# Source of the hand-fetched tile's node indices: read from the transposed edge-source array on chip, replacing a host-packed input

A Trainium2 kernel in raw Bass, reviewed for correctness before it was run.

## The reference

~~~python
import numpy as np
import jax
import jax.numpy as jnp
def _softmax(x, axis=-1):
    return jax.nn.softmax(x, axis=axis)
def _gelu(x):
    return jax.nn.gelu(x, approximate=True)
def _silu(x):
    return jax.nn.silu(x)
def _sigmoid(x):
    return jax.nn.sigmoid(x)
def _layernorm(x, axis=-1, eps=1e-05):
    m = jnp.mean(x, axis=axis, keepdims=True)
    v = jnp.var(x, axis=axis, keepdims=True)
    return (x - m) / jnp.sqrt(v + eps)
def _scatter_add(tgt, idx, src, axis=0):
    return tgt.at[idx].add(src)
def _segment_sum(src, seg, n):
    return jax.ops.segment_sum(src, seg, n)
kernel_name = 'mk_gnn_resnorm_d2_gnn_r8_042810'
def setup_inputs(seed: int=0):
    np.random.seed(seed)
    _w = jnp.asarray
    def _rec_inputs():
        import jax
        import jax.numpy as jnp
        _gk = jax.random.key(seed)
        x = -0.0001006 + 1 * jax.random.normal(jax.random.fold_in(_gk, 1), (12500, 96), jnp.float32)
        _s = jax.random.randint(jax.random.fold_in(_gk, 2), (200000,), 0, 12500, jnp.int32)
        _d = jax.random.randint(jax.random.fold_in(_gk, 3), (200000,), 0, 12500, jnp.int32)
        _loop = jnp.arange(12500, dtype=jnp.int32)
        src = jnp.concatenate([_s, _d, _loop])
        dst = jnp.concatenate([_d, _s, _loop])
        _o = jnp.argsort(dst, stable=True)
        src = src[_o]
        dst = dst[_o]
        edge_attr_4 = 0.000714719 + 1.00021 * jax.random.normal(jax.random.fold_in(_gk, 11), (412500, 4), jnp.float32)
        edge_weight1 = 0.000614103 + 0.999867 * jax.random.normal(jax.random.fold_in(_gk, 13), (412500, 1), jnp.float32)
        return (x, src, dst, edge_attr_4, edge_weight1)
    x, src, dst, edge_attr_4, edge_weight1 = _rec_inputs()
    def _L0_gnn_setup():
        import jax, jax.numpy as jnp
        import numpy as np
        N = 6250
        E = 100000
        C = 96
        def _lin_params(key, fan_in, fan_out):
            k1, k2 = jax.random.split(key)
            bound = 1.0 / np.sqrt(fan_in)
            W = jax.random.uniform(k1, (fan_in, fan_out), minval=-bound, maxval=bound, dtype=jnp.float32)
            b = jax.random.uniform(k2, (fan_out,), minval=-bound, maxval=bound, dtype=jnp.float32)
            return (W, b)
        def _gine_conv(x, src, dst, e, W1, b1, W2, b2):
            msg = jax.nn.relu(x[src] + e)
            agg = jax.ops.segment_sum(msg, dst, num_segments=x.shape[0])
            h = x + agg
            h = jax.nn.relu(h @ W1 + b1)
            h = jax.nn.relu(h @ W2 + b2)
            return h
        key = jax.random.key(seed)
        ks = jax.random.split(key, 10)
        x = jax.random.normal(ks[0], (N, C), dtype=jnp.float32)
        edge_index = jax.random.randint(ks[1], (2, E), 0, N, dtype=jnp.int64)
        edge_attr = jax.random.normal(ks[2], (E, 1), dtype=jnp.float32)
        W_l0, b_l0 = _lin_params(ks[3], 1, C)
        W_l1, b_l1 = _lin_params(ks[4], C, C)
        W00, b00 = _lin_params(ks[5], C, C)
        W01, b01 = _lin_params(ks[6], C, C)
        W10, b10 = _lin_params(ks[7], C, C)
        W11, b11 = _lin_params(ks[8], C, C)
        return {'x': x, 'edge_index': edge_index, 'edge_attr': edge_attr, 'W_l0': W_l0, 'b_l0': b_l0, 'W_l1': W_l1, 'b_l1': b_l1, 'W00': W00, 'b00': b00, 'W01': W01, 'b01': b01, 'W10': W10, 'b10': b10, 'W11': W11, 'b11': b11}
    _L0_gnn_all = _L0_gnn_setup()
    _L0_gnn_in = {k: v for k, v in _L0_gnn_all.items() if k in ('W_l0', 'b_l0', 'W_l1', 'b_l1', 'W00', 'b00', 'W01', 'b01', 'W10', 'b10', 'W11', 'b11')}
    del _L0_gnn_all
    def _L1_gnn_setup():
        import jax, jax.numpy as jnp
        import numpy as np
        EPS = 1e-05
        def _mlp(h, W, b, gamma, beta):
            h = jax.nn.relu(h @ W + b)
            mu = jnp.mean(h, axis=0)
            var = jnp.mean(jnp.square(h - mu), axis=0)
            return gamma * (h - mu) * jax.lax.rsqrt(var + EPS) + beta
        key = jax.random.key(seed)
        ks = jax.random.split(key, 10)
        N, E, C_in, C_out, E_dim = (6250, 100000, 96, 96, 4)
        x = jax.random.normal(ks[0], (N, C_in), dtype=jnp.float32)
        edge_index = jax.random.randint(ks[1], (2, E), 0, N, dtype=jnp.int64)
        edge_attr = jax.random.normal(ks[2], (E, E_dim), dtype=jnp.float32)
        s = lambda fan_in: 1.0 / np.sqrt(fan_in)
        W_node = jax.random.uniform(ks[3], (C_in, C_out), jnp.float32, -s(C_in), s(C_in))
        b_node = jnp.zeros((C_out,), jnp.float32)
        g_node = jnp.ones((C_out,), jnp.float32)
        beta_node = jnp.zeros((C_out,), jnp.float32)
        W_edge = jax.random.uniform(ks[4], (E_dim, C_out), jnp.float32, -s(E_dim), s(E_dim))
        b_edge = jnp.zeros((C_out,), jnp.float32)
        g_edge = jnp.ones((C_out,), jnp.float32)
        beta_edge = jnp.zeros((C_out,), jnp.float32)
        M_in = 2 * C_in + C_out
        W_msg = jax.random.uniform(ks[5], (M_in, C_out), jnp.float32, -s(M_in), s(M_in))
        b_msg = jnp.zeros((C_out,), jnp.float32)
        g_msg = jnp.ones((C_out,), jnp.float32)
        beta_msg = jnp.zeros((C_out,), jnp.float32)
        return dict(x=x, edge_index=edge_index, edge_attr=edge_attr, W_node=W_node, b_node=b_node, g_node=g_node, beta_node=beta_node, W_edge=W_edge, b_edge=b_edge, g_edge=g_edge, beta_edge=beta_edge, W_msg=W_msg, b_msg=b_msg, g_msg=g_msg, beta_msg=beta_msg)
    _L1_gnn_all = _L1_gnn_setup()
    _L1_gnn_in = {k: v for k, v in _L1_gnn_all.items() if k in ('W_node', 'b_node', 'g_node', 'beta_node', 'W_edge', 'b_edge', 'g_edge', 'beta_edge', 'W_msg', 'b_msg', 'g_msg', 'beta_msg')}
    del _L1_gnn_all
    return {'x': x, 'src': src, 'dst': dst, 'edge_attr_4': edge_attr_4, 'edge_weight1': edge_weight1, 'L0_gnn_W_l0': _L0_gnn_in['W_l0'], 'L0_gnn_b_l0': _L0_gnn_in['b_l0'], 'L0_gnn_W_l1': _L0_gnn_in['W_l1'], 'L0_gnn_b_l1': _L0_gnn_in['b_l1'], 'L0_gnn_W00': _L0_gnn_in['W00'], 'L0_gnn_b00': _L0_gnn_in['b00'], 'L0_gnn_W01': _L0_gnn_in['W01'], 'L0_gnn_b01': _L0_gnn_in['b01'], 'L0_gnn_W10': _L0_gnn_in['W10'], 'L0_gnn_b10': _L0_gnn_in['b10'], 'L0_gnn_W11': _L0_gnn_in['W11'], 'L0_gnn_b11': _L0_gnn_in['b11'], 'L1_gnn_W_node': _L1_gnn_in['W_node'], 'L1_gnn_b_node': _L1_gnn_in['b_node'], 'L1_gnn_g_node': _L1_gnn_in['g_node'], 'L1_gnn_beta_node': _L1_gnn_in['beta_node'], 'L1_gnn_W_edge': _L1_gnn_in['W_edge'], 'L1_gnn_b_edge': _L1_gnn_in['b_edge'], 'L1_gnn_g_edge': _L1_gnn_in['g_edge'], 'L1_gnn_beta_edge': _L1_gnn_in['beta_edge'], 'L1_gnn_W_msg': _L1_gnn_in['W_msg'], 'L1_gnn_b_msg': _L1_gnn_in['b_msg'], 'L1_gnn_g_msg': _L1_gnn_in['g_msg'], 'L1_gnn_beta_msg': _L1_gnn_in['beta_msg']}
def reference(x, src, dst, edge_attr_4, edge_weight1, L0_gnn_W_l0, L0_gnn_b_l0, L0_gnn_W_l1, L0_gnn_b_l1, L0_gnn_W00, L0_gnn_b00, L0_gnn_W01, L0_gnn_b01, L0_gnn_W10, L0_gnn_b10, L0_gnn_W11, L0_gnn_b11, L1_gnn_W_node, L1_gnn_b_node, L1_gnn_g_node, L1_gnn_beta_node, L1_gnn_W_edge, L1_gnn_b_edge, L1_gnn_g_edge, L1_gnn_beta_edge, L1_gnn_W_msg, L1_gnn_b_msg, L1_gnn_g_msg, L1_gnn_beta_msg):
    import jax
    import jax.numpy as jnp
    def _L0_gnn_ref(x, edge_index, edge_attr, W_l0, b_l0, W_l1, b_l1, W00, b00, W01, b01, W10, b10, W11, b11):
        import jax, jax.numpy as jnp
        import numpy as np
        N = 6250
        E = 100000
        C = 96
        def _lin_params(key, fan_in, fan_out):
            k1, k2 = jax.random.split(key)
            bound = 1.0 / np.sqrt(fan_in)
            W = jax.random.uniform(k1, (fan_in, fan_out), minval=-bound, maxval=bound, dtype=jnp.float32)
            b = jax.random.uniform(k2, (fan_out,), minval=-bound, maxval=bound, dtype=jnp.float32)
            return (W, b)
        def _gine_conv(x, src, dst, e, W1, b1, W2, b2):
            msg = jax.nn.relu(x[src] + e)
            agg = jax.ops.segment_sum(msg, dst, num_segments=x.shape[0])
            h = x + agg
            h = jax.nn.relu(h @ W1 + b1)
            h = jax.nn.relu(h @ W2 + b2)
            return h
        src, dst = (edge_index[0], edge_index[1])
        e = jax.nn.relu(edge_attr @ W_l0 + b_l0) @ W_l1 + b_l1
        h = _gine_conv(x, src, dst, e, W00, b00, W01, b01)
        h = jax.nn.relu(h)
        h = _gine_conv(h, src, dst, e, W10, b10, W11, b11)
        h = jax.nn.relu(h)
        return h
    def _L1_gnn_ref(x, edge_index, edge_attr, W_node, b_node, g_node, beta_node, W_edge, b_edge, g_edge, beta_edge, W_msg, b_msg, g_msg, beta_msg):
        import jax, jax.numpy as jnp
        import numpy as np
        EPS = 1e-05
        def _mlp(h, W, b, gamma, beta):
            h = jax.nn.relu(h @ W + b)
            mu = jnp.mean(h, axis=0)
            var = jnp.mean(jnp.square(h - mu), axis=0)
            return gamma * (h - mu) * jax.lax.rsqrt(var + EPS) + beta
        node_feat = _mlp(x, W_node, b_node, g_node, beta_node)
        edge_feat = _mlp(edge_attr, W_edge, b_edge, g_edge, beta_edge)
        row, col = (edge_index[0], edge_index[1])
        message = jnp.concatenate([x[row], x[col], edge_feat], axis=1)
        message = _mlp(message, W_msg, b_msg, g_msg, beta_msg)
        agg = jax.ops.segment_sum(message, col, num_segments=node_feat.shape[0])
        return agg + node_feat
    edge_index = jnp.stack([src, dst])
    x = _layernorm(x + _L0_gnn_ref(x, edge_index, edge_weight1, L0_gnn_W_l0, L0_gnn_b_l0, L0_gnn_W_l1, L0_gnn_b_l1, L0_gnn_W00, L0_gnn_b00, L0_gnn_W01, L0_gnn_b01, L0_gnn_W10, L0_gnn_b10, L0_gnn_W11, L0_gnn_b11), axis=-1)
    x = _layernorm(x + _L1_gnn_ref(x, edge_index, edge_attr_4, L1_gnn_W_node, L1_gnn_b_node, L1_gnn_g_node, L1_gnn_beta_node, L1_gnn_W_edge, L1_gnn_b_edge, L1_gnn_g_edge, L1_gnn_beta_edge, L1_gnn_W_msg, L1_gnn_b_msg, L1_gnn_g_msg, L1_gnn_beta_msg), axis=-1)
    return x
_drawn_inputs = setup_inputs
def setup_inputs(seed=0):
    import zlib
    import numpy as np
    out = dict(_drawn_inputs(seed))
    spreads = {'L1_gnn_b_node': (0.0, 0.1),
     'L1_gnn_g_node': (1.0, 0.6),
     'L1_gnn_beta_node': (0.0, 0.633),
     'L1_gnn_b_edge': (0.0, 0.1),
     'L1_gnn_g_edge': (1.0, 0.2),
     'L1_gnn_beta_edge': (0.0, 0.1),
     'L1_gnn_b_msg': (0.0, 0.1),
     'L1_gnn_g_msg': (1.0, 0.2),
     'L1_gnn_beta_msg': (0.0, 0.1)}
    factors = {'L0_gnn_b00': 3.708, 'L0_gnn_b10': 8.0, 'L0_gnn_b11': 8.0}
    for name, (base, spread) in spreads.items():
        noise = np.random.default_rng([zlib.crc32(name.encode()), seed]).standard_normal(out[name].shape)
        drawn = base * np.exp(spread * noise) if base else spread * noise
        out[name] = jnp.asarray(drawn.astype(out[name].dtype))
    for name, factor in factors.items():
        out[name] = (out[name] * factor).astype(out[name].dtype)
    return out
~~~

## The kernel before

This version passed the check below.

Parts that the change does not touch are left out, as marked.

~~~python
from contextlib import ExitStack
import concourse.bass as bass
from concourse import mybir
F32 = mybir.dt.float32
BF16 = mybir.dt.bfloat16
I32 = mybir.dt.int32
ALU = mybir.AluOpType
ACT = mybir.ActivationFunctionType
AX_X = mybir.AxisListType.X
P = 128
T = 26
W = 112
R = 32
CH = 4
CHUNKS = [(t, min(CH, T - t)) for t in range(0, T, CH)]
NC_ = len(CHUNKS)
V = 4
U = 2
LEAD = 2
EARLY = 2
NB = 4
Q = V * NC_
QH = U * NC_
NODE_TILES = 2
UN = 10
EPS = 1e-5
# ... lines 27 to 32 left out
GROUPS = [(c, c) for c in range(NC_)]
BATCH = 8
HAND = [(V - 1, 15, ((1, 0, 48), (2, 48, 88), (3, 88, 128)))]
HAND_OF = {"conv0": 1, "conv1": 1, "last": 1}
def hand_rows(tiles, j):
    return [(HAND[h], h, lo, hi) for h in range(tiles) for at, lo, hi in HAND[h][2] if at == j]
def group_tiles(g):
    first, last = GROUPS[g]
    return CHUNKS[first][0], sum(CHUNKS[last])
def pool_tiles(tiles, j, g):
    by_hand = [t for slab, t, _ in HAND[:tiles] if slab == j]
    return [t for t in range(*group_tiles(g)) if t not in by_hand]
def need(eng, sem, count):
# ... lines 46 to 60 left out
class Marks:
# ... lines 62 to 65 left out
    def wait(self, eng, name, i):
        eng.wait_ge(self.sem, len(self.names) * i + self.names.index(name) + 1)
def staged(eng, iters, width, plan, ahead=None, start=None, side=()):
    parts = V // U
# ... lines 70 to 98 left out
def gnn_kernel(nc, a, out):
    NPAD, C = a["x_rows"].shape
    N = a["nodes"]
    E = a["edges"]
    S = slabs_of(E)
    ITERS = S // V
    STEP = NODE_TILES * P
    STEPS = NPAD // STEP
    TILES = NPAD // P
    EPAD = S * T * P
    C1 = C + 1
    D = a["ea_nat"].shape[0]
    KW = a["w_hid0"].shape[0]
    KE = a["w_hid1"].shape[0]
    HEADS = S * NC_
    COLS = EPAD // P
    PAIRS = V // U
    FIRST = ITERS - inner_steps(N, NPAD, S) // PAIRS
    PIECE = COLS // ITERS
    assert STEPS % UN == 0 and COLS % ITERS == 0 and S <= P and N < NPAD and C + R <= P
    ctx = ExitStack()
    with ctx:
        def sb(name, shape, dt=F32, where=ctx):
            return where.enter_context(nc.sbuf_tensor(name, shape, dt))
        stage = [0]
        def pools(where, **banks):
            stage[0] += 1
            return {n: [where.enter_context(nc.psum_tensor(f"ps{stage[0]}_{n}{i}", [P, 512], F32)) for i in range(k)]
                    for n, k in banks.items()}
        class Sems(dict):
# ... lines 129 to 131 left out
            def __missing__(self, n):
                self[n] = nc.alloc_semaphore(f"{self.block}_{n}")
# ... lines 134 to 142 left out
        fits = sb("fits", [1, 1], I32)
        hand_i = [sb(f"hand_i{h}", [1, P], I32) for h in range(len(HAND))]
        ident = sb("ident", [P, P])
        node_row = sb("node_row", [P, P])
# ... lines 147 to 174 left out
        h1_rows = nc.dram_tensor("h1_rows", (NPAD, C), F32, kind="Internal").ap()
        p_rows = nc.dram_tensor("p_rows", (NPAD, C), F32, kind="Internal").ap()
        q_rows = nc.dram_tensor("q_rows", (NPAD, C), F32, kind="Internal").ap()
        w_parts = nc.dram_tensor("w_parts", (4, EPAD), BF16, kind="Internal").ap()
        ea_parts = nc.dram_tensor("ea_parts", (3 * D + 1, EPAD), BF16, kind="Internal").ap()
        nf_rows = nc.dram_tensor("nf_rows", (NPAD, C), F32, kind="Internal").ap()
        w_hid0_rows = nc.dram_tensor("w_hid0_rows", (KW, C), BF16, kind="Internal").ap()
        near = nc.dram_tensor("near", (S, T * P), BF16, kind="Internal").ap()
        early_idx = [sb(f"early_idx{j}", [P, T], I32) for j in range(V)]
        early_got = [sb(f"early_got{j}", [P, T * C]) for j in range(EARLY)]
        next_pass = {p: {f"idx{j}": nc.alloc_semaphore(f"{p}_idx{j}") for j in range(V)} for p in ("last", "conv1")}
        early = {n: nc.alloc_semaphore(f"early_{n}") for j in range(EARLY) for n in (f"got{j}{g}" for g in range(len(GROUPS)))}
        early |= {n: nc.alloc_semaphore(f"early_{n}") for n in ("const", "cols", "nearout", *(f"idx{j}" for j in range(V)))}
# ... lines 188 to 192 left out
        for l in range(2):
            for i in range(2):
                consts += [(w_conv[l][i], a[f"w_conv{l}_{i}"]), (b_conv[l][i], a[f"b_conv{l}_{i}"])]
        def load_slab_idx(sp, to, slab, sem):
            sp.dma_start(to[:], a["src_t"][bass.ds(slab, 1)].rearrange("s p t -> (s p) t")).then_inc(sem, 16)
        def gather(gp, table, to, index, t, sem):
            gp.indirect_dma_start(to[:, t * C:(t + 1) * C], None, table, bass.IndirectOffsetOnAxis(index[:, t:t + 1], 0)).then_inc(sem, 16)
        def chain(eng, sem):
            count = [0]
# ... lines 202 to 215 left out
        class Preparation:
# ... lines 217 to 229 left out
            def gathers(self, gp, s):
                for j in range(EARLY):
                    gp.wait_ge(early[f"idx{j}"], 16)
                    for g in range(len(GROUPS)):
                        for t in range(*group_tiles(g)):
                            gather(gp, a["x_rows"], early_got[j], early_idx[j], t, early[f"got{j}{g}"])
# ... lines 236 to 318 left out
        def edge_pass(name, table, y=None, split_edges=False, stats=False, last=False):
            K = KE + 1 if last else KW
            HC = C + R if last else C
            M = C1 if last else C
            HANDS = HAND_OF[name]
            with ExitStack() as st:
# ... lines 325 to 340 left out
                AT = 64 if stats else 0
# ... lines 342 to 359 left out
                WIDE, TW = 2 * NODE_TILES * C, 2 * NODE_TILES
# ... lines 361 to 363 left out
                    parts = sb(f"{name}_parts", [C, NC_ * 6], F32, st)
                    mv1 = sb(f"{name}_mv1", [C, 2], F32, st)
                    xs = sb("xs", [P, NODE_TILES * C], F32, st)
                    xt = sb("xt", [C1, STEP], F32, st)
                    parts_y = sb("parts_y", [P, NODE_TILES * 6], F32, st)
                    mv_y = sb("mv_y", [P, NODE_TILES * 2], F32, st)
                    rstd = sb("rstd", [P, NODE_TILES], F32, st)
                    shift = sb("shift", [P, NODE_TILES], F32, st)
                    nf = sb("nf", [P, NODE_TILES * C], F32, st)
                    nf_sq = sb("nf_sq", [P, NODE_TILES * C], F32, st)
                    zeros = sb("zeros", [C, STEP], F32, st)
                    none = sb("none", [1, C], F32, st)
                    rows_out = sb("pq_out", [P, 2, NODE_TILES * C], F32, st)
                if not last:
                    z = sb(f"{name}_z", [C1, STEP], F32, st)
                    END = STEPS - inner_steps(N, NPAD, S)
                    assert END % 2 == 0 and 2 * STEP <= 512
                    def end_part(at, n, parts=P):
                        return [got[V - 1 - w][0:parts, at:at + n] for w in range(END // 2)]
                    z_end, rows_end = end_part(0, 2 * STEP, C1), end_part(2 * STEP, 2 * WIDE)
                    if stats:
                        at = 2 * STEP + 2 * WIDE
                        xs_end, nf_end, sq_end = (end_part(at + i * WIDE, WIDE) for i in range(3))
                        at += 3 * WIDE
                        mv_end, parts_end = end_part(at, 2 * TW), end_part(at + 2 * TW, 6 * TW)
                        rstd_end, shift_end = end_part(at + 8 * TW, TW), end_part(at + 9 * TW, TW)
                if split_edges:
                    cols = sb("cols", [C, STEP], F32, st)
                    rows_out = sb("h1_out", [P, NODE_TILES * C], F32, st)
                ps = pools(st, hid=1, pre=2, win=2, own=1, **(dict(feat=1, node=1) if stats else dict(f=1, tot=1) if last else dict(node=1, e=1)))
                if split_edges:
                    pieces = -(-COLS // 512)
                    wide = -(-COLS // pieces)
                    cuts = [(x[:, 0:min(wide, COLS - c * wide)], slice(c * wide, min((c + 1) * wide, COLS)))
                            for c, x in enumerate([*ps["hid"], *ps["pre"], *ps["win"], *ps["node"], *ps["own"]][:pieces])]
                    assert len(cuts) == pieces and D * PIECE <= 512
                if split_edges:
                    base_bank, count_bank = ps["e"][0][:, 0:S], ps["e"][0][:, S:S + 4]
                iota = ps["own"][0][:, CH * C:CH * C + P]
                squares = ps["own"][0][:, 0:CH * C]
                turned = [x[:, 512 - W:512] for x in ps["win"]]
                s = Sems(st, name)
                s.update(early if split_edges else next_pass[name])
                following = None if last else next_pass["conv1" if split_edges else "last"]
                block = st.enter_context(nc.Block())
                NEAR = 3
                def left(k, q):
                    return Q * k + q - 1
                def turn(k, j):
                    return PAIRS * k + j // U
                def load_rows(sp, r, slab):
                    src, n = (ea_parts, 3 * D + 1) if last else (w_parts, 4)
                    at = bass.ds(slab * (T * P), T * P)
                    for i in range(3):
                        sp.dma_start(row[r][AT + i * n:AT + (i + 1) * n, :], src[:, at]).then_inc(s[f"row{r}"], 16)
                    if last:
                        sp.dma_start(row[r][KE:KE + 1, :], near[bass.ds(slab, 1), :]).then_inc(s[f"row{r}"], 16)
                    if stats:
                        for i in range(3):
                            n = 3 * D + 1
                            sp.dma_start(srow[r][i * n:(i + 1) * n, :], ea_parts[:, at]).then_inc(s[f"srow{r}"], 16)
                ROWS = 16 * (4 if last else 3)
                def load_idx(sp, j, slab):
                    load_slab_idx(sp, idx[j], slab, s[f"idx{j}"])
                def load_hand(sp, h, k):
                    sp.dma_start(hand_i[h][:], a["hand"][:, bass.ds((k * len(HAND) + h) * P, P)]).then_inc(s[f"hand_idx{h}"], 16)
                def fetch_rows(sp, k, j, final):
                    for (slab, t, _), h, lo, hi in hand_rows(HANDS, j):
                        sp.wait_ge(s[f"hand_idx{h}"], 16 * (k + 1))
                        sp.nop(nofuse=True)
                        if not opening(k):
                            sp.wait_ge(s["add"], Q * (k - 1) + NC_ * slab + t // CH + 1)
                        sp.nop(nofuse=True)
                        for at in range(lo, hi, BATCH):
                            _, nodes = nc.values_load_multi_w_load_instructions(
                                hand_i[h][0:1, at:at + BATCH], engines=(mybir.EngineType.SP,), min_val=0, max_val=NPAD - 1,
                                skip_runtime_bounds_check_because="src names rows of the table, and the padding its last one")
                            for p, node in zip(range(at, at + BATCH), nodes):
                                sp.dma_start(got[slab][p:p + 1, t * C:(t + 1) * C], table[bass.ds(node, 1), :]).then_inc(s[f"hand{h}"], 16)
                        if hi == P and not final:
                            load_hand(sp, h, k + 1)
                w_hid = w_hid1 if last else w_hid0_at if stats else w_hid0
                def hidden(pe, r, q, n):
                    t0, nt = CHUNKS[q % NC_]
                    need(pe, s["rhid"], n)
                    if last:
                        need(pe, s["hot_t"], n)
                    pe.matmul(ps["hid"][0][0:HC, 0:nt * P], w_hid[:], row[r][AT:AT + K, t0 * P:(t0 + nt) * P],
                              start=True, stop=True).then_inc(s["hid"], 1)
                def features(pe, r, q, b, n, free):
                    t0, nt = CHUNKS[q % NC_]
                    need(pe, s["rf"], n)
                    pe.matmul(ps["feat"][0][0:C, 0:nt * P], w_hid1[0:KE, 0:C], srow[r][:, t0 * P:(t0 + nt) * P],
                              start=True, stop=True).then_inc(s["f"], 1)
                def relu_hidden(act, q, b, n, free):
                    nt = CHUNKS[q % NC_][1]
                    act.wait_ge(s["hid"], n + 1)
                    need(act, s["pre"], free)
                    act.activation(hid[b][0:C, 0:nt * P], ps["hid"][0][0:C, 0:nt * P], ACT.Relu).then_inc(s["rhid"], 1)
                def relu_features(act, q, b, n, free):
                    nt = CHUNKS[q % NC_][1]
                    act.wait_ge(s["f"], n + 1)
                    need(act, s["bn"], free)
                    act.activation(feat[b][:, 0:nt * P], ps["feat"][0][0:C, 0:nt * P], ACT.Relu).then_inc(s["rf"], 1)
                def tiles_of(x, nt, stride):
                    return x[:, 0:nt * stride].rearrange("p (t c) -> p t c", c=stride)[:, :, 0:C]
                def part_of(q, i, nt):
                    at = part[q % NB][:, i * CH * C1:i * CH * C1 + nt * C1]
                    return at.rearrange("p (t c) -> p t c", c=C1)
                def relu_message(act, q, b, n, free, part_free):
                    nt = CHUNKS[q % NC_][1]
                    m3 = tiles_of(ps["pre"][b], nt, C)
                    act.wait_ge(s["add"], n + 1)
                    if last:
                        need(act, s["sq"], free)
                        act.activation(tiles_of(msg[b], nt, C), m3, ACT.Relu).then_inc(s["msg"], 1)
                    need(act, s["seg"], part_free)
                    act.activation(part_of(q, 0, nt)[:, :, 0:C], m3, ACT.Relu).then_inc(s["part0"], 1)
                def subtract_first(v, q, b, n):
                    nt = CHUNKS[q % NC_][1]
                    v.wait_ge(s["part0"], n + 1)
                    m3 = tiles_of(ps["pre"][b], nt, C)
                    v.scalar_tensor_tensor(out=m3, in0=m3, scalar=0.0, in1=part_of(q, 0, nt)[:, :, 0:C],
                                           op0=ALU.max, op1=ALU.subtract).then_inc(s["rem"], 1)
                def second_part(act, q, b, n):
                    nt = CHUNKS[q % NC_][1]
                    act.wait_ge(s["rem"], n + 1)
                    act.copy(part_of(q, 1, nt)[:, :, 0:C], tiles_of(ps["pre"][b], nt, C)).then_inc(s["part1"], 1)
                def third_part(v, q, b, n):
                    nt = CHUNKS[q % NC_][1]
                    v.wait_ge(s["part1"], n + 1)
# ... lines 495 to 505 left out
                def square_message(act, q, b, n, sq_free):
# ... lines 507 to 509 left out
                    act.activation(tiles_of(sq[b], nt, C), tiles_of(msg[b], nt, C), ACT.Square).then_inc(s["sq"], 1)
                def batch_statistics(v, slab, q, b, n):
                    nt = CHUNKS[q % NC_][1]
                    c = q % NC_
                    v.wait_ge(s["rf"], n + 1)
                    if c == 0:
                        need(v, s["flush"], slab)
                    v.bn_stats(parts[:, c * 6:(c + 1) * 6], feat[b][:, 0:nt * P]).then_inc(s["bn"], 1)
                    if c == NC_ - 1:
                        v.wait_ge(s["bn"], n + 1)
                        need(v, s["keep"], slab)
                        v.nop(nofuse=True)
                        v.bn_aggr(mv1[:], parts[:]).then_inc(s["flush"], 1)
                        v.wait_ge(s["flush"], slab + 1)
                        v.tensor_copy(slab_mv[:, bass.ds(slab * 2, 2)], mv1[:]).then_inc(s["keep"], 1)
                def add_gathered(v, j, q, b, n):
                    t0, nt = CHUNKS[q % NC_]
# ... lines 527 to 534 left out
                def prepare(v):
# ... lines 536 to 560 left out
                    if split_edges:
# ... lines 562 to 567 left out
                        go(v.memset(w_hid1[:], 0.0))
                        v.wait_ge(s["hf"], 16 * len(hid_loads))
                        for x, m, to in ((hid_f[0], pick[0], w_hid0[:]), (hid_f[1], pick[1], w_hid1[0:KE, 0:C])):
                            K = x.shape[0]
# ... lines 572 to 580 left out
                        go(v.tensor_copy(w_hid1[:, C:C + R], tail_f[:]))
                        v.wait_ge(s["const"], 16 * len(consts))
                        v.wait_ge(s["wp2"], len(cuts))
                        go(v.tensor_copy(iota, node_row[:]))
                        done()
# ... lines 586 to 632 left out
                START = max(1, ITERS - STEPS // PAIRS) if last else FIRST
# ... lines 634 to 639 left out
                def node_cols(i):
                    return bass.ds(i * STEP, STEP)
                def node_y(i):
                    return y[:, bass.ds(i * (NODE_TILES * C), NODE_TILES * C)]
                def store_rows(act, i, table, tile):
                    act.dma_start(table[node_cols(i), :].rearrange("(t p) c -> p t c", p=P),
# ... lines 646 to 727 left out
                def residual(i):
# ... lines 729 to 734 left out
                    for t in range(NODE_TILES):
                        on_dve.of(v.bn_stats(parts_y[:, t * 6:(t + 1) * 6], y[:, bass.ds((i * NODE_TILES + t) * C, C)]))
                    on_dve.wait(v, "stat1", i)
                    v.nop(nofuse=True)
                    for t in range(NODE_TILES):
                        on_dve.of(v.bn_aggr(mv_y[:, 2 * t:2 * t + 2], parts_y[:, t * 6:(t + 1) * 6]))
                def layer_norm(i):
# ... lines 742 to 748 left out
                    for t in range(NODE_TILES):
                        on_dve.of(v.tensor_scalar(xs[:, t * C:(t + 1) * C], y[:, bass.ds((i * NODE_TILES + t) * C, C)],
                                                  rstd[:, t:t + 1], shift[:, t:t + 1], ALU.mult, ALU.add))
                def relu_nf(i):
# ... lines 753 to 756 left out
                    for t in range(NODE_TILES):
                        on_dve.of(v.tensor_scalar(nf[:, t * C:(t + 1) * C], ps["node"][0][:, t * C:(t + 1) * C],
                                                  0.0, is_node[:, bass.ds(i * NODE_TILES + t, 1)], ALU.max, ALU.mult))
                def add_nf(i):
                    v = nc.vector
# ... lines 762 to 798 left out
                ENDS = range(0 if last else END // 2)
# ... lines 800 to 924 left out
                def sync_end(sp):
                    if split_edges:
                        for w in ENDS:
                            sp.wait_ge(s["e_rows"], w + 1)
                            sp.dma_start(end_rows(h1_rows, w, TW), rows_of(rows_end[w], TW)).then_inc(s["e_out"], 16)
                        sp.wait_ge(s["e_out"], 16 * len(ENDS))
                        sp.wait_ge(s["n_out"], 16 * (STEPS - END) + 1)
                        return
                    sp.dma_start(p_rows[NPAD - 1:NPAD, :], none[:]).then_inc(s["pad"], 16)
                    for w in ENDS:
                        sp.wait_ge(s["e_rows"], 2 * (w + 1))
                        full = TW - (1 if w == len(ENDS) - 1 else 0)
                        sp.dma_start(end_rows(p_rows, w, full), rows_of(rows_end[w], full)).then_inc(s["e_out"], 16)
                        if full < TW:
                            sp.dma_start(p_rows[NPAD - P:NPAD - 1, :], rows_end[w][0:P - 1, full * C:TW * C]).then_inc(s["e_out"], 16)
                    for w in ENDS:
                        sp.wait_ge(s["e_rf"], TW * (w + 1))
                        sp.dma_start(end_rows(nf_rows, w, TW), rows_of(nf_end[w], TW)).then_inc(s["e_out"], 16)
                    sp.wait_ge(s["e_out"], 16 * (3 * len(ENDS) + 1))
                    sp.wait_ge(s["pad"], 16)
                    sp.wait_ge(s["n_out"], 48 * (STEPS - END) + 1)
                def gpsimd_end(gp):
                    if stats:
                        gp.wait_ge(s["e_a"], len(ENDS))
                        gp.memset(sums[0:C, NPAD - END * STEP:NPAD], 0.0).then_inc(s["e_clear"], 1)
                        gp.wait_ge(s["e_clear"], 1)
# ... lines 951 to 974 left out
                def sync_windows(sp):
# ... lines 976 to 979 left out
                    def landed(k, j):
                        for g in range(len(GROUPS)):
                            sp.wait_ge(s[f"got{j}{g}"], 16 * len(pool_tiles(HANDS, j, g)) * k)
                            sp.nop(nofuse=True)
                    def slab_idx(k, j):
# ... lines 985 to 996 left out
                    def slab_rows(k, j):
# ... lines 998 to 1002 left out
                        if last:
                            free("pre", k, j)
                            _, firsts = nc.values_load_multi_w_load_instructions(
                                head_i[0:1, bass.ds((k * V + j) * NC_, NC_)], engines=(mybir.EngineType.SP,), min_val=0, max_val=N - R,
                                skip_runtime_bounds_check_because="head_i is clamped where it is made")
                            for c, h in enumerate(firsts):
                                sp.dma_start(w_q[r][C:C + R, c * C:(c + 1) * C], q_rows[bass.ds(h, R), :]).then_inc(s[f"q{r}"], 16)
                    if not split_edges:
                        for j in range(V - LEAD, V):
# ... lines 1012 to 1034 left out
                def load_piece(sp, k):
# ... lines 1036 to 1038 left out
                    sp.dma_start(e_f[:].rearrange("p (d i) -> p d i", d=D),
                                 a["ea_nat"][:, :, bass.ds(k * PIECE, PIECE)].rearrange("d p i -> p d i")).then_inc(s["ef"], 16)
                def store_parts(sp, k):
                    sp.wait_ge(s["estep"], k + 1)
                    sp.nop(nofuse=True)
                    for i in range(3):
                        sp.dma_start(ea_parts[i * D:(i + 1) * D, :].rearrange("d (p i) -> p d i", p=P)[:, :, bass.ds(k * PIECE, PIECE)],
                                     e_p[:, i * D * PIECE:(i + 1) * D * PIECE].rearrange("p (d i) -> p d i", d=D)
                                     ).then_inc(s["eout"], 16)
# ... lines 1048 to 1150 left out
                def vector_windows(v):
# ... lines 1152 to 1165 left out
                    def add_window(k, q):
                        j, c, _, _ = chunk(q)
                        if c < NC_ - 1:
                            return
                        b = v.value_load(base_i[0:1, bass.ds(k * V + j, 1)], min_val=0, max_val=N - W)
                        r = j % U
                        v.wait_ge(s["turned"], k * V + j + 1)
                        need(v, s[f"win{1 - r}"], turn(k, j) + r)
                        at = sums[0:M, bass.ds(b, W)]
                        if last:
                            v.tensor_reduce(slab_sum[:, bass.ds(k * V + j, 1)], turned[r][0:C, :], AX_X, ALU.add).then_inc(s["ssum"], 1)
                        v.tensor_tensor(at, at, turned[r][0:M, :], ALU.add).then_inc(s[f"win{r}"], 1)
                    def one_hot(k, q):
                        j, _, t0, nt = chunk(q)
                        need(v, s["seg"], left(k, q))
                        v.tensor_tensor(hot[q % 2][:, 0:nt * W].rearrange("p (t w) -> p t w", w=W),
                                        iota[:, 0:W].unsqueeze(1).to_broadcast([P, nt, W]),
                                        rel[:, bass.ds((k * V + j) * T + t0, nt)].unsqueeze(2).to_broadcast([P, nt, W]),
                                        ALU.is_equal).then_inc(s["hot"], 1)
                    def add_rows(k, q):
                        j, c, _, _ = chunk(q)
                        for g, (start, _) in enumerate(GROUPS):
                            if c == start:
                                v.wait_ge(s[f"got{j}{g}"], 16 * len(pool_tiles(HANDS, j, g)) * (k + 1))
                        for h, (slab, t, _) in enumerate(HAND[:HANDS]):
                            if (slab, t // CH) == (j, c):
                                v.wait_ge(s[f"hand{h}"], 16 * P * (k + 1))
                        add_gathered(v, j, q, q % 2, Q * k + q)
                    def add_constants(k, q):
# ... lines 1195 to 1213 left out
                NW = TILES
                def sync_general(sp):
# ... lines 1216 to 1225 left out
                    def body(k):
                        if not opening(k):
                            sp.wait_ge(s["slab"], k)
                            sp.nop(nofuse=True)
                        load_slab_idx(sp, idx[0], k, s["gidx"])
                        load_rows(sp, 0, k)
                    if split_edges:
                        for j in range(V):
                            sp.wait_ge(s[f"idx{j}"], 16)
                        for j in range(EARLY):
                            for g in range(len(GROUPS)):
                                t0, t1 = group_tiles(g)
                                sp.wait_ge(s[f"got{j}{g}"], 16 * (t1 - t0))
                    sp.nop(nofuse=True)
                    repeat(sp, S, body)
                def gpsimd_general(gp):
                    def body(k):
                        need(gp, s["slab"], k)
                        if last:
                            gp.wait_ge(s["qidx"], k + 1)
# ... lines 1246 to 1291 left out
                def vector_general(v):
                    if split_edges:
                        repeat(v, ITERS, lambda k: split_piece(v, k))
                    def body(k):
                        need(v, s["slab"], k)
                        v.tensor_scalar(dst[:], rel[:, bass.ds(k * T, T)], base_all[:, bass.ds(k, 1)], None,
                                        ALU.add).then_inc(s["dst"], 1)
                        v.wait_ge(s["dst"], k + 1)
                        if last:
                            v.tensor_scalar(q_idx[:], dst[:], 0.0, None, ALU.max).then_inc(s["qidx"], 1)
                        for c, (t0, nt) in enumerate(CHUNKS):
# ... lines 1303 to 1322 left out
                            with v.Fori(0, NW) as w:
                                v.tensor_scalar(off[:, 0:nt], dst[:, t0:t0 + nt], first[:, bass.ds(w, 1)], None,
                                                ALU.subtract).then_inc(s["off"], 1)
                                v.wait_ge(s["off"], n * NW + w + 1)
# ... lines 1327 to 1330 left out
                                v.wait_ge(s["win1"], n * NW + w + 1)
                                at = sums[0:M, bass.ds(w * P, P)]
                                v.tensor_tensor(at, at, ps["win"][0][0:M, 0:P], ALU.add).then_inc(s["win0"], 1)
                                v.wait_ge(s["win0"], n * NW + w + 1)
                            if last:
                                add_squares(v, c, 0, n)
                        v.drain().then_inc(s["slab"], 1)
                    repeat(v, S, body)
                    if last:
                        v.tensor_reduce(slab_sum[:, 0:1], sums[0:C, :], AX_X, ALU.add).then_inc(s["ssum"], 1)
                        v.wait_ge(s["ssum"], 1)
                def both(eng, windows, general):
# ... lines 1343 to 1345 left out
                    def in_general():
                        general(eng)
                        node_steps(eng, 0, [(s["slab"], S)])
                        if not last and eng is nc.sync:
                            eng.wait_ge(s["step"], STEPS + 1)
# ... lines 1351 to 1407 left out
                def _(act):
                    if split_edges:
# ... lines 1410 to 1415 left out
                        act.wait_ge(s["set_ones"], 32)
                        act.wait_ge(s["wx"], len(cuts))
                        for i in (1, 2):
                            for c, (bank, at) in enumerate(cuts):
                                act.wait_ge(s[f"wrest{i - 1}"], c + 1)
                                act.copy(w_p[i][:, at], bank).then_inc(s[f"wp{i}"], 1)
                        for i in range(3):
                            act.wait_ge(s[f"wp{i}"], len(cuts))
                            act.dma_start(w_parts[i:i + 1, :].rearrange("o (p i) -> (o p) i", p=P), w_p[i][:]).then_inc(s["wout"], 16)
                    if last:
# ... lines 1426 to 1456 left out
        def finish(y):
            BANK, BANKS, TURN = 5, 4, 10
            ON_POOL, LAST_POOL, LAST_DVE = 5, 3, 3
            GS, PAIRS_OF = TILES // BANK, TURN // BANK
            HS = TILES // TURN
            assert TILES % TURN == 0 and BANK * C <= 512
            with ExitStack() as st:
# ... lines 1464 to 1561 left out
                    v.wait_ge(s["f_pe"], 1)
                    go(v.tensor_copy(w_fin[C:C + 2, :], ps["f"][0][C:C + 2, 0:C]))
                    done()
                    v.drain().then_inc(s["w"], 1)
                    for g in range(GS + 3):
                        if g < GS:
                            add_products(g)
                        if 0 < g <= GS:
                            moments(g - 1)
                        if 1 < g <= GS + 1:
                            gather_moments(g - 2)
                        if g > 2 and (g - 3) % PAIRS_OF == PAIRS_OF - 1:
                            scales((g - 3) // PAIRS_OF)
                    normalize_last(HS - 1)
                @block.sync
                def _(sp):
                    for h in range(HS):
                        sp.wait_ge(s["n"], sum(len(shares(i)[0]) for i in range(h + 1)))
                        sp.wait_ge(s["pool"], sum(len(shares(i)[2]) for i in range(h + 1)))
                        if h == HS - 1:
                            sp.wait_ge(s["dve_n"], LAST_DVE)
                        sp.dma_start(out[h * TURN * P:(h + 1) * TURN * P, :].rearrange("(t p) c -> p t c", p=P),
                                     y[:, h * TURN * C:(h + 1) * TURN * C].rearrange("p (t c) -> p t c", c=C)).then_inc(s["out"], 16)
                    sp.wait_ge(s["out"], 16 * HS)
        edge_pass("conv0", a["x_rows"], split_edges=True)
        y = sb("y", [P, TILES * C])
        edge_pass("conv1", h1_rows, y, stats=True)
        edge_pass("last", p_rows, y, last=True)
        finish(y)
def kernel(x, src, dst, edge_attr_4, edge_weight1, **w):
    import numpy as np
    import concourse.bacc as bacc
    from concourse.bass_utils import run_bass_kernel_spmd
    N, C = x.shape
    E = src.shape[0]
    S = slabs_of(E)
    EPAD = S * T * P
    NPAD = -(-N // (UN * NODE_TILES * P)) * UN * NODE_TILES * P
    f32 = np.float32
    def padded(v, n, fill):
        v = np.asarray(v)
        return np.concatenate([v, np.full((n - v.shape[0],) + v.shape[1:], fill, v.dtype)])
    def row(v):
        return np.asarray(v).reshape(1, -1)
    def col(v):
        return np.asarray(v).reshape(-1, 1)
    def parts_of(W, b):
        return np.tile(np.concatenate([W, W, W, b]), (3, 1))
    D = edge_attr_4.shape[1]
    rows = padded(x, NPAD, 0)
    src_p = padded(src, EPAD, NPAD - 1).reshape(S, T, P)
    dst_p = padded(dst, EPAD, -1).reshape(S, T, P)
    heads = dst_p[:, ::CH, 0]
    first_iter = S // U - inner_steps(N, NPAD, S)
    due = ((np.arange(S) // U - first_iter + 1) * NODE_TILES * P).astype(f32).reshape(1, -1)
    tail = np.zeros((3 * (3 * D + 1) + 1, R), f32)
    tail[3 * D] = -np.arange(R)
    tail[-1] = 1
    W_msg = np.asarray(w["L1_gnn_W_msg"])
    zero = np.zeros((1, C), f32)
    arrays = {
        "x_rows": rows,
        "x_tiles": rows.reshape(-1, P, C).transpose(1, 0, 2).reshape(P, -1),
        "x_cols": rows.T,
        "src_t": src_p.transpose(0, 2, 1),
        "hand": np.stack([src_p[slab::V, t] for slab, t, _ in HAND], axis=1).reshape(1, -1),
        "dst_t": dst_p.transpose(2, 0, 1).reshape(P, S * T),
        "dst_n": dst_p.reshape(S, T * P),
        "heads": heads.reshape(1, -1),
        "heads_s": heads,
        "due": due,
        "w_nat": padded(edge_weight1, EPAD, 0).reshape(1, P, -1),
        "ea_nat": padded(edge_attr_4, EPAD, 0).T.reshape(D, P, -1),
        "is_edge": (np.arange(EPAD) < E).astype(mybir.dt.np(BF16)).reshape(1, -1),
        "ident": np.eye(P, dtype=f32),
        "node_row": np.tile(np.arange(P, dtype=f32), (P, 1)),
        "is_node": (np.arange(NPAD) < N).astype(f32).reshape(-1, P).T,
        "first": np.tile(np.arange(0, NPAD, P, dtype=f32), (P, 1)),
        "w_hid0": parts_of(w["L0_gnn_W_l0"], row(w["L0_gnn_b_l0"])),
        "w_e0": np.concatenate([w["L0_gnn_W_l1"], row(w["L0_gnn_b_l1"])]),
        "w_hid1": parts_of(w["L1_gnn_W_edge"], row(w["L1_gnn_b_edge"])),
        "pick0": np.repeat(np.eye(3, dtype=f32), 4, axis=0),
        "pick1": np.repeat(np.eye(3, dtype=f32), 3 * D + 1, axis=0),
        "tail": tail,
        "w_msg_e": W_msg[2 * C:],
        "b_msg": row(w["L1_gnn_b_msg"]),
        "w_wide": np.concatenate([np.concatenate([W_msg[:C], W_msg[C:2 * C], w["L1_gnn_W_node"]], axis=1),
                                  np.concatenate([zero, zero, row(w["L1_gnn_b_node"])], axis=1)]),
        "gb_edge": np.concatenate([col(w["L1_gnn_g_edge"]), col(w["L1_gnn_beta_edge"])], axis=1),
        "gb_msg": np.concatenate([col(w["L1_gnn_g_msg"]), col(w["L1_gnn_beta_msg"])], axis=1),
        "gb_node": np.concatenate([row(w["L1_gnn_g_node"]), row(w["L1_gnn_beta_node"])], axis=1),
    }
    for l in range(2):
        for i in range(2):
            arrays[f"w_conv{l}_{i}"] = np.concatenate([w[f"L0_gnn_W{l}{i}"], row(w[f"L0_gnn_b{l}{i}"])])
            arrays[f"b_conv{l}_{i}"] = col(w[f"L0_gnn_b{l}{i}"])
    arrays = {f"in_{n}": np.ascontiguousarray(v) for n, v in arrays.items()}
    nc = bacc.Bacc("TRN2", target_bir_lowering=False, num_devices=1)
    aps = {n: nc.dram_tensor(n, v.shape, mybir.dt.from_np(v.dtype), kind="ExternalInput").ap() for n, v in arrays.items()}
    out = nc.dram_tensor("out", (NPAD, C), F32, kind="ExternalOutput").ap()
    gnn_kernel(nc, {n[3:]: v for n, v in aps.items()} | {"edges": E, "nodes": N}, out)
    r = run_bass_kernel_spmd(nc, [arrays], core_ids=[0])
    return r.results[0]["out"][:N]
~~~

## The change

The kernel fetches one tile per window trip through the sync queue, one row at a time, and needs that tile's 128 source indices in a one-partition buffer. They used to come from a separate input that the host sliced out of the source list. The change drops that input and reads the same 128 integers from `src_t` with a strided DMA, one column of one slab. The destination is viewed as `[1, 128, 1]` so that both sides of the copy have the same shape.

~~~diff
--- before.py
+++ after.py
@@ -425,9 +425,12 @@
                 ROWS = 16 * (4 if last else 3)
                 def load_idx(sp, j, slab):
                     load_slab_idx(sp, idx[j], slab, s[f"idx{j}"])
                 def load_hand(sp, h, k):
-                    sp.dma_start(hand_i[h][:], a["hand"][:, bass.ds((k * len(HAND) + h) * P, P)]).then_inc(s[f"hand_idx{h}"], 16)
+                    slab, t, _ = HAND[h]
+                    sp.dma_start(hand_i[h][:].rearrange("o (p i) -> o p i", i=1),
+                                 a["src_t"][bass.ds(k * V + slab, 1), :, t:t + 1],
+                                 allow_slow_non_contiguous=True).then_inc(s[f"hand_idx{h}"], 16)
                 def fetch_rows(sp, k, j, final):
                     for (slab, t, _), h, lo, hi in hand_rows(HANDS, j):
                         sp.wait_ge(s[f"hand_idx{h}"], 16 * (k + 1))
                         sp.nop(nofuse=True)
@@ -1623,9 +1626,8 @@
         "x_rows": rows,
         "x_tiles": rows.reshape(-1, P, C).transpose(1, 0, 2).reshape(P, -1),
         "x_cols": rows.T,
         "src_t": src_p.transpose(0, 2, 1),
-        "hand": np.stack([src_p[slab::V, t] for slab, t, _ in HAND], axis=1).reshape(1, -1),
         "dst_t": dst_p.transpose(2, 0, 1).reshape(P, S * T),
         "dst_n": dst_p.reshape(S, T * P),
         "heads": heads.reshape(1, -1),
         "heads_s": heads,
~~~

## The check

The check is the build for the chip, then a run in the instruction-level simulator with its race detector on. The run must end, and the outputs must be finite and agree with the reference within bounds. The ways it can end:

A. it passes
B. a data race: two accesses to the same memory (SBUF, PSUM or DRAM) that nothing orders, a PSUM bank conflict among them
C. a semaphore race: a wait that different increments can meet, or an increment or clear that is not ordered with a wait and can change what the wait sees
D. deadlock or hang: instructions wait on each other for ever, whether the build finds the cycle, the simulator stops, or the run times out
E. NaN or inf turns up in an output or on the way
F. wrong values: finite, but they differ from the reference by more than the check allows
G. a read of memory that was never written or still holds another tile's data, or an access out of bounds
H. the build refuses the kernel: no space, an operand or instruction that the hardware rules do not allow, or a check of the builder such as low-precision accumulation
I. the chip stops the program with an error

## The review, before the run

The change touches one DMA, `load_hand`, and removes one host array. Everything downstream still sees 128 int32 values in `hand_i[h]` and 16 counts on `hand_idx{h}`.

**Same values.** `src_p` is `(S, T, P)`. The old input held `src_p[slab::V, t]` stacked over `HAND`, so block `k * len(HAND) + h` was `src_p[k*V + slab, t, :]`. The new source is `src_t[k*V + slab, :, t]` with `src_t = src_p.transpose(0, 2, 1)`, which is the same vector in the same partition order. With `HAND = [(V - 1, 15, ...)]` it is slab 4k+3, column 15. The host makes `src_t` contiguous with `np.ascontiguousarray`. The dtype is int32 on both sides, so there is no cast on the sync queue.

**Bounds.** 412500 edges over T·P = 3328 give 123.95, so at least 124 slabs; taking S = 124, ITERS is 31 and the last slab read is 4·30+3 = 123. The prefetch `load_hand(sp, h, k + 1)` is guarded by `not final`. The old form needed k+1 ≤ 30 as well, so the bound has not moved. Column 15 lies inside T = 26. `k * V + j` over a loop value is an expression the kernel already uses.

**Shapes.** The destination `hand_i[h][:].rearrange("o (p i) -> o p i", i=1)` is `[1, 128, 1]`. The source `[ds(..., 1), :, t:t+1]` is `[1, 128, 1]` with a 104-byte step between elements. On the SBUF side dim 0 is the single partition and the later dim steps elements inside its row. That satisfies the rule in the Trainium skill's SBUF page that partitions come from dim 0 alone.

**Descriptors.** A strided last dim lowers to one descriptor per element, here 128 of 4 bytes. The first dim that is not 1 is 128 on both sides, so 16 engines get about 8 each. That is far under the 65,535 limit of the skill's DMA page. It is slow but legal.

**Semaphore count.** The DMA still carries `.then_inc(s[f"hand_idx{h}"], 16)`. The reader waits for `16 * (k + 1)`, and load k+1 is issued only after trip k's last batch. One load is in flight per semaphore, so partial completions of two loads cannot mix.

**Reuse of `hand_i`.** The sync engine reads it into registers in batches of `BATCH = 8`. The ranges 0–48, 48–88 and 88–128 are all multiples of 8. The next load is issued under `hi == P`, after the last batch in the same queue's program order. A slower DMA does not change that order, and the next trip waits for its completion before reading.

**`got` rows and `hand{h}`.** The 128 row fetches, the wait `16 * P * (k + 1)` and the `add` guard are untouched. The indices stay in 0..NPAD−1, as `min_val` and `max_val` declare.

**DRAM ordering.** `src_t` is an external input that the code shown only reads. Sharing it with `load_slab_idx` adds reads, not a writer.

**Other users of the old input.** The shown code has one use of `a["hand"]`, the line replaced. A use in an omitted line would raise a KeyError at build. The omitted lines are unchanged, and the first load most naturally calls `load_hand` too.

**Numerics and initialisation.** No arithmetic changes. All 128 words of `hand_i` are written before any is read, so a stale or unwritten index cannot reach the row fetch.

**Least trusted place.** This is the DMA call itself: whether the builder accepts `allow_slow_non_contiguous=True` and a 4-byte strided pattern with a register-held offset on the sync queue. No shown line uses that argument. The explicit opt-in and the matching 3-D views suit a builder that objects to such patterns unless told otherwise, so a refusal looks unlikely. Longer latency can only delay the row fetches; no wait depends on elapsed time.

Chances: A 0.87, B 0.02, C 0.01, D 0.01, E 0.005, F 0.01, G 0.01, H 0.06, I 0.005.

Forecast: A

## The result

The version passed the check. It also gave the right result on a Trainium2 chip.

## An earlier try

An earlier version of this change was refused by the build:

~~~text
ValueError: Your last dimension for in_src_t ap.ap=[[26, 128]] isn't contiguous! This results in O(n) DMAs for 1 element each. Fix or silence with `dma_start(..., allow_slow_non_contiguous=True)` or `with nc.allow_non_contiguous_dma(reason=...)`, which add [1, 1] padding
  line 1367, in both: in_windows()
  line 1346, in in_windows: windows(eng)
  line 1016, in sync_windows: load_hand(sp, h, 0)
  line 430, in load_hand: sp.dma_start(hand_i[h][:].rearrange("o (p i) -> o p i", i=1),
~~~

From that version to this one:

~~~diff
--- before.py
+++ after.py
@@ -422,19 +422,20 @@
                         for i in range(3):
                             n = 3 * D + 1
                             sp.dma_start(srow[r][i * n:(i + 1) * n, :], ea_parts[:, at]).then_inc(s[f"srow{r}"], 16)
                 ROWS = 16 * (4 if last else 3)
                 def load_idx(sp, j, slab):
                     load_slab_idx(sp, idx[j], slab, s[f"idx{j}"])
                 def load_hand(sp, h, k):
                     slab, t, _ = HAND[h]
                     sp.dma_start(hand_i[h][:].rearrange("o (p i) -> o p i", i=1),
-                                 a["src_t"][bass.ds(k * V + slab, 1), :, t:t + 1]).then_inc(s[f"hand_idx{h}"], 16)
+                                 a["src_t"][bass.ds(k * V + slab, 1), :, t:t + 1],
+                                 allow_slow_non_contiguous=True).then_inc(s[f"hand_idx{h}"], 16)
                 def fetch_rows(sp, k, j, final):
                     for (slab, t, _), h, lo, hi in hand_rows(HANDS, j):
                         sp.wait_ge(s[f"hand_idx{h}"], 16 * (k + 1))
                         sp.nop(nofuse=True)
                         if not opening(k):
                             sp.wait_ge(s["add"], Q * (k - 1) + NC_ * slab + t // CH + 1)
                         sp.nop(nofuse=True)
                         for at in range(lo, hi, BATCH):
                             _, nodes = nc.values_load_multi_w_load_instructions(
~~~

## Which parts matter

Each of these was run through the same check:

- the change without its part at lines 1627 to 1627 (from `"hand": np.stack([src_p[slab::V, t] for slab, t, _ in HAND], axis=1).r`) of the kernel before: passed the check

## Why

The change holds because the new DMA delivers the same 128 integers to the same buffer, under the same semaphore count and in the same queue order as the old one.

**Whether the builder accepts the pattern.** This is the only place where a shown run failed. The slice `a["src_t"][bass.ds(k * V + slab, 1), :, t:t + 1]` reduces to 128 elements with a step of 26 (T), which the tool printed as `ap.ap=[[26, 128]]`. The earlier try had the same source and destination without the flag, and the build stopped in `load_hand(sp, h, 0)` with "Your last dimension for in_src_t ap.ap=[[26, 128]] isn't contiguous!". Adding `allow_slow_non_contiguous=True` is the whole difference between the two versions. By the message it adds "[1, 1] padding", and the new version passed.

**Same values.** The removed host array held `src_p[slab::V, t]`. With `"src_t": src_p.transpose(0, 2, 1)`, element p of the new column is `src_p[k * V + slab, t, p]`, in the same order. For `HAND = [(V - 1, 15, ...)]` that is slab 4k+3, column 15. Indexing with `k + slab`, or with another `t` below 26, would most likely have built and fetched rows for the wrong edges, giving finite wrong values (not run).

**Destination.** `hand_i` has the shape `[1, P]`. The view `"o (p i) -> o p i", i=1` keeps the one partition in dim 0 and steps elements along its row. The values stay in one row, which is how `hand_i[h][0:1, at:at + BATCH]` reads them.

**Counts.** `hand_idx{h}` gets 16 from load 0, and trip k waits for `16 * (k + 1)`. Load k+1 is issued only at `if hi == P and not final`, so one load is in flight at a time. Trip k+1 then waits for 16(k+2), which is exactly the total after that load. A second load issued before that point could have let partial completions fill the wait (not run).

**Overwriting `hand_i`.** The ranges 0–48, 48–88 and 88–128 are read in batches of 8, giving 6, 5 and 5 batches. Each batch's row fetches use the loaded values in `table[bass.ds(node, 1), :]`. By the time `load_hand(sp, h, k + 1)` is reached on the same queue, the last batch has been read and used. A slower load changes nothing here, because the next trip waits for it.

**Removal of the host array.** The change with `"hand"` kept as an input passed, and so did the change with it removed. The new DMA therefore does not depend on the removal. The removal does depend on the new DMA, because the old line looked up `a["hand"]`. The build with the key gone also shows that no line it evaluated still looks up `a["hand"]`.

The evidence does not settle what the 128 single-element transfers cost in time. It also does not show which of the `windows` and `general` paths the runs took, nor any other graph size.

## On a chip

The run on a Trainium2 chip gave the right result. If it took the `windows` path, where the build trace places `load_hand`, the strided read and its completion count held there for these inputs. The speed is still open: the Trainium skill's page "DMA: Bandwidth & Descriptors" says a strided last dimension lowers to one descriptor per element, and no timing is shown.

## The review in hindsight

The forecast was right. The deciding step was to separate what changed (one access pattern) from what did not (16 counts, one load in flight, the guard `hi == P and not final`), and then to map `src_t` back to `src_p` index by index.

The review named the builder's view of the strided last dimension as the least trusted place and read the flag as the opt-in for it. The earlier try confirms both, since the same DMA without the flag was refused. The 0.06 on H sat on the right place.

Two points it left as likely are now closed. The build trace shows the first load calling `load_hand(sp, h, 0)`, and the build with the array removed passed, so no evaluated line still needed it.

One argument has a further support. Under the reuse of `hand_i`, the review argued from program order, which was right; the row fetches' use of `node` is another reason that the register reads have finished by then.

## What to carry to other kernels

When a DMA's source is swapped for a slice of another array, write the old and new element formulas side by side and check the order, the bounds and the dtype, since a wrong index that stays in range may well build. Then reduce the new pattern by dropping its size-1 dimensions: if the last step left on the DRAM side is greater than 1, expect the builder to want an explicit opt-in in a raw Bass kernel, as it did in the earlier try. Check also that the counts and the issue point of the load stay the same, that one load is in flight per semaphore, or the wait takes the total of those in flight, or those it does not count are issued only after a wait for the counted ones, and that nothing overwrites the source while a slower transfer still reads it.
